# Setup of the edge scale on the Vector engine, and the scaling of the first gathered source tile

A Trainium2 kernel in raw Bass, reviewed for correctness before it was run.

## The reference

~~~python
import numpy as np
import jax
import jax.numpy as jnp
def _softmax(x, axis=-1):
    return jax.nn.softmax(x, axis=axis)
def _gelu(x):
    return jax.nn.gelu(x, approximate=True)
def _silu(x):
    return jax.nn.silu(x)
def _sigmoid(x):
    return jax.nn.sigmoid(x)
def _layernorm(x, axis=-1, eps=1e-05):
    m = jnp.mean(x, axis=axis, keepdims=True)
    v = jnp.var(x, axis=axis, keepdims=True)
    return (x - m) / jnp.sqrt(v + eps)
def _scatter_add(tgt, idx, src, axis=0):
    return tgt.at[idx].add(src)
def _segment_sum(src, seg, n):
    return jax.ops.segment_sum(src, seg, n)
kernel_name = 'mk_gnn_resnorm_d2_gnn_r64_18499d'
def setup_inputs(seed: int=0):
    np.random.seed(seed)
    _w = jnp.asarray
    def _rec_inputs():
        import jax
        import jax.numpy as jnp
        _gk = jax.random.key(seed)
        x = -0.000202 + 1 * jax.random.normal(jax.random.fold_in(_gk, 1), (50000, 128), jnp.float32)
        src = jax.random.randint(jax.random.fold_in(_gk, 2), (12500,), 0, 50000, jnp.int32)
        dst = jnp.minimum((50000 * jax.random.uniform(jax.random.fold_in(_gk, 3), (12500,)) ** 2.0).astype(jnp.int32), 49999)
        _o = jnp.argsort(dst, stable=True)
        src = src[_o]
        dst = dst[_o]
        edge_type_16 = jax.random.randint(jax.random.fold_in(_gk, 12), (12500,), 0, 16, jnp.int32)
        edge_weight = jax.random.uniform(jax.random.fold_in(_gk, 13), (12500,), jnp.float32, 0.0, 0.999998)
        return (x, src, dst, edge_type_16, edge_weight)
    x, src, dst, edge_type_16, edge_weight = _rec_inputs()
    def _L0_gnn_setup():
        import jax, jax.numpy as jnp
        import numpy as np
        N = 50000
        E = 9375
        C_IN = 128
        C_OUT = 128
        LN_EPS = 1e-05
        def layer_norm(h, gamma, beta):
            mu = jnp.mean(h, axis=-1, keepdims=True)
            var = jnp.var(h, axis=-1, keepdims=True)
            return (h - mu) * jax.lax.rsqrt(var + LN_EPS) * gamma + beta
        key = jax.random.key(seed)
        ks = jax.random.split(key, 8)
        x = jax.random.normal(ks[0], (N, C_IN), dtype=jnp.float32)
        edge_index = jax.random.randint(ks[1], (2, E), 0, N, dtype=jnp.int64)
        edge_weight = jax.random.uniform(ks[2], (E,), dtype=jnp.float32)
        lim1 = 1.0 / np.sqrt(C_IN)
        pool_w = jax.random.uniform(ks[3], (C_IN, C_IN), minval=-lim1, maxval=lim1, dtype=jnp.float32)
        pool_b = jax.random.uniform(ks[4], (C_IN,), minval=-lim1, maxval=lim1, dtype=jnp.float32)
        lim2 = 1.0 / np.sqrt(2 * C_IN)
        final_w = jax.random.uniform(ks[5], (2 * C_IN, C_OUT), minval=-lim2, maxval=lim2, dtype=jnp.float32)
        final_b = jax.random.uniform(ks[6], (C_OUT,), minval=-lim2, maxval=lim2, dtype=jnp.float32)
        return {'x': x, 'edge_index': edge_index, 'edge_weight': edge_weight, 'pool_w': pool_w, 'pool_b': pool_b, 'ln_pool_g': jnp.ones((C_IN,), jnp.float32), 'ln_pool_b': jnp.zeros((C_IN,), jnp.float32), 'final_w': final_w, 'final_b': final_b, 'ln_final_g': jnp.ones((C_OUT,), jnp.float32), 'ln_final_b': jnp.zeros((C_OUT,), jnp.float32), 'coeff_raw': jnp.float32(0.5)}
    _L0_gnn_all = _L0_gnn_setup()
    _L0_gnn_in = {k: v for k, v in _L0_gnn_all.items() if k in ('pool_w', 'pool_b', 'ln_pool_g', 'ln_pool_b', 'final_w', 'final_b', 'ln_final_g', 'ln_final_b', 'coeff_raw')}
    del _L0_gnn_all
    def _L1_gnn_setup():
        import jax, jax.numpy as jnp
        import numpy as np
        N = 100000
        E = 25000
        IN_CH = 128
        OUT_CH = 128
        NUM_REL = 16
        NUM_BASES = 8
        key = jax.random.key(seed)
        k1, k2, k3, k4, k5, k6 = jax.random.split(key, 6)
        x = jax.random.normal(k1, (N, IN_CH), dtype=jnp.float32)
        edge_index = jax.random.randint(k2, (2, E), 0, N, dtype=jnp.int64)
        edge_type = jax.random.randint(k3, (E,), 0, NUM_REL, dtype=jnp.int64)
        wscale = np.sqrt(6.0 / (IN_CH + OUT_CH)).astype(np.float32)
        weight = jax.random.uniform(k4, (NUM_BASES + 1, IN_CH, OUT_CH), dtype=jnp.float32, minval=-wscale, maxval=wscale)
        cscale = np.sqrt(6.0 / (NUM_REL + NUM_BASES)).astype(np.float32)
        comp = jax.random.uniform(k5, (NUM_REL, NUM_BASES), dtype=jnp.float32, minval=-cscale, maxval=cscale)
        bias = jnp.zeros((OUT_CH,), dtype=jnp.float32)
        return {'x': x, 'weight': weight, 'comp': comp, 'bias': bias, 'edge_index': edge_index, 'edge_type': edge_type, 'num_nodes': N}
    _L1_gnn_all = _L1_gnn_setup()
    _L1_gnn_in = {k: v for k, v in _L1_gnn_all.items() if k in ('weight', 'comp', 'bias')}
    del _L1_gnn_all
    return {'x': x, 'src': src, 'dst': dst, 'edge_type_16': edge_type_16, 'edge_weight': edge_weight, 'L0_gnn_pool_w': _L0_gnn_in['pool_w'], 'L0_gnn_pool_b': _L0_gnn_in['pool_b'], 'L0_gnn_ln_pool_g': _L0_gnn_in['ln_pool_g'], 'L0_gnn_ln_pool_b': _L0_gnn_in['ln_pool_b'], 'L0_gnn_final_w': _L0_gnn_in['final_w'], 'L0_gnn_final_b': _L0_gnn_in['final_b'], 'L0_gnn_ln_final_g': _L0_gnn_in['ln_final_g'], 'L0_gnn_ln_final_b': _L0_gnn_in['ln_final_b'], 'L0_gnn_coeff_raw': _L0_gnn_in['coeff_raw'], 'L1_gnn_weight': _L1_gnn_in['weight'], 'L1_gnn_comp': _L1_gnn_in['comp'], 'L1_gnn_bias': _L1_gnn_in['bias']}
def reference(x, src, dst, edge_type_16, edge_weight, L0_gnn_pool_w, L0_gnn_pool_b, L0_gnn_ln_pool_g, L0_gnn_ln_pool_b, L0_gnn_final_w, L0_gnn_final_b, L0_gnn_ln_final_g, L0_gnn_ln_final_b, L0_gnn_coeff_raw, L1_gnn_weight, L1_gnn_comp, L1_gnn_bias):
    import jax
    import jax.numpy as jnp
    def _L0_gnn_ref(x, edge_index, edge_weight, pool_w, pool_b, ln_pool_g, ln_pool_b, final_w, final_b, ln_final_g, ln_final_b, coeff_raw):
        import jax, jax.numpy as jnp
        import numpy as np
        N = 50000
        E = 9375
        C_IN = 128
        C_OUT = 128
        LN_EPS = 1e-05
        def layer_norm(h, gamma, beta):
            mu = jnp.mean(h, axis=-1, keepdims=True)
            var = jnp.var(h, axis=-1, keepdims=True)
            return (h - mu) * jax.lax.rsqrt(var + LN_EPS) * gamma + beta
        src, dst = (edge_index[0], edge_index[1])
        coeff = jax.nn.softplus(coeff_raw)
        edge_features = x[src] * (1.0 + coeff * edge_weight[:, None])
        pooled = edge_features @ pool_w + pool_b
        pooled = jax.nn.relu(layer_norm(pooled, ln_pool_g, ln_pool_b))
        aggregate = jax.ops.segment_max(pooled, dst, num_segments=x.shape[0])
        aggregate = jnp.maximum(aggregate, 0.0)
        h = jnp.concatenate([x, aggregate], axis=-1)
        h = h @ final_w + final_b
        return jax.nn.relu(layer_norm(h, ln_final_g, ln_final_b))
    def _L1_gnn_ref(x, weight, comp, bias, edge_index, edge_type, num_nodes):
        import jax, jax.numpy as jnp
        import numpy as np
        N = 100000
        E = 25000
        IN_CH = 128
        OUT_CH = 128
        NUM_REL = 16
        NUM_BASES = 8
        src = edge_index[0]
        dst = edge_index[1]
        num_bases = comp.shape[1]
        coeff = comp[edge_type]
        msg = x[src]
        aggs = [jax.ops.segment_sum(msg * coeff[:, b:b + 1], dst, num_segments=num_nodes) for b in range(num_bases)]
        agg = jnp.stack(aggs, axis=1)
        deg = jax.ops.segment_sum(jnp.ones((src.shape[0],), dtype=x.dtype), dst, num_segments=num_nodes)
        agg = agg / jnp.maximum(deg, 1.0)[:, None, None]
        feat = jnp.concatenate([agg.reshape(num_nodes, -1), x], axis=1)
        out = feat @ weight.reshape(-1, weight.shape[-1]) + bias
        return out
    edge_index = jnp.stack([src, dst])
    x = _layernorm(x + _L0_gnn_ref(x, edge_index, edge_weight, L0_gnn_pool_w, L0_gnn_pool_b, L0_gnn_ln_pool_g, L0_gnn_ln_pool_b, L0_gnn_final_w, L0_gnn_final_b, L0_gnn_ln_final_g, L0_gnn_ln_final_b, L0_gnn_coeff_raw), axis=-1)
    x = _layernorm(x + _L1_gnn_ref(x, L1_gnn_weight, L1_gnn_comp, L1_gnn_bias, edge_index, edge_type_16, 50000), axis=-1)
    return x
_drawn_inputs = setup_inputs
def setup_inputs(seed=0):
    import zlib
    import numpy as np
    out = dict(_drawn_inputs(seed))
    spreads = {'L0_gnn_ln_pool_g': (1.0, 0.2),
     'L0_gnn_ln_pool_b': (0.0, 0.62),
     'L0_gnn_ln_final_g': (1.0, 0.2),
     'L0_gnn_ln_final_b': (0.0, 0.1),
     'L1_gnn_bias': (0.0, 0.1)}
    factors = {'edge_weight': 8.0, 'L0_gnn_pool_b': 5.554}
    for name, (base, spread) in spreads.items():
        noise = np.random.default_rng([zlib.crc32(name.encode()), seed]).standard_normal(out[name].shape)
        drawn = base * np.exp(spread * noise) if base else spread * noise
        out[name] = jnp.asarray(drawn.astype(out[name].dtype))
    for name, factor in factors.items():
        out[name] = (out[name] * factor).astype(out[name].dtype)
    return out
~~~

## The kernel before

This version passed the check below.

Parts that the change does not touch are left out, as marked.

~~~python
from contextlib import ExitStack
import concourse.bass as bass
from concourse import mybir
P = 128
CH = 4
SRC = CH
NB = 8
REL = 16
PARTS = 3
LN_EPS = 1e-5
SKIP = 1 << 20
SLOTS = 4
UNROLL = 2 * SLOTS
TYPE_TILES = 2 * SLOTS
PAIR = 2
ALU = mybir.AluOpType
ACT = mybir.ActivationFunctionType
F32 = mybir.dt.float32
BF16 = mybir.dt.bfloat16
I32 = mybir.dt.int32
U32 = mybir.dt.uint32
U8 = mybir.dt.uint8
AX_X = mybir.AxisListType.X
# ... lines 24 to 27 left out
class Chain:
# ... lines 29 to 36 left out
    def link(self, ins):
        self.need(self.mark(ins))
def run_steps(eng, plan, step, chain=None, marks=()):
    marks = list(marks)
    for first, last, unrolled in plan:
# ... lines 42 to 56 left out
def gnn_kernel(nc, x, src_cols, dst_cols, dst_next_cols, dst_rows, dst_prev_rows, type_line,
               weight_cols, pool_w, pool_b, ln_pool_g, ln_pool_b, final_w, final_b, ln_final_g, ln_final_b,
               coeff_raw, weight, comp, bias, out):
    N, D = x.shape
    TILES = src_cols.shape[1]
    EP = TILES * P
    ROWS = CH * P
    DENSE = -(-N // ROWS)
    TAIL = (N - (DENSE - 1) * ROWS) // CH
    EDGE = -(-TILES // CH)
    GROUPS = DENSE + EDGE
    LAST_TILES = TILES - (EDGE - 1) * CH
    PAIRS = TILES // PAIR
    assert DENSE == TILES and D == P and (N - (DENSE - 1) * ROWS) % CH == 0 and TILES % PAIR == 0
    LAST_A = GROUPS + 6
    LOOP_A = 3 * SLOTS
    LOOP_A_END = LOOP_A + (DENSE - 2 - LOOP_A) // UNROLL * UNROLL
    LOOP_E = -(-(DENSE + 7) // SLOTS) * SLOTS
    LOOP_E_END = LOOP_E + (GROUPS - 1 - LOOP_E) // SLOTS * SLOTS
    PLAN_A = [(0, LOOP_A - 1, 0), (LOOP_A, LOOP_A_END - 1, UNROLL), (LOOP_A_END, LOOP_E - 1, 0),
              (LOOP_E, LOOP_E_END - 1, SLOTS), (LOOP_E_END, LAST_A, 0)]
    LAST_C = PAIRS + 3
    LOOP_C = 2 * SLOTS
    LOOP_C_END = LOOP_C + (PAIRS - 2 - LOOP_C) // UNROLL * UNROLL
    PLAN_C = [(0, LOOP_C - 1, 0), (LOOP_C, LOOP_C_END - 1, UNROLL), (LOOP_C_END, LAST_C, 0)]
    x1_table = nc.dram_tensor("x1_table", [N, D], F32).ap()
    mask_line = nc.dram_tensor("mask_line", [1, TILES * P], U8).ap()
    x_dst_table = nc.dram_tensor("x_dst_table", [P, TILES * D], F32).ap()
    with ExitStack() as ctx:
        def sb(name, shape, dt=F32):
            return ctx.enter_context(nc.sbuf_tensor(name, shape, dt))
        def sem(name):
            return ctx.enter_context(nc.semaphore(name))
# ... lines 90 to 105 left out
        ones_sq = sb("ones_sq", [P, P])
        soft = sb("soft", [P, 7])
        src_i = sb("src_i", [P, TILES], I32)
        dst_i = sb("dst_i", [P, TILES], I32)
        dst_n = sb("dst_n", [P, TILES], I32)
        scat_i = sb("scat_i", [P, TILES], I32)
        same_next = sb("same_next", [P, TILES])
        e_scale = sb("e_scale", [P, TILES])
        e_weight = sb("e_weight", [P, TILES])
        inv_deg = sb("inv_deg", [P, TILES])
        same_prev = sb("same_prev", [P, EP], U8)
# ... lines 117 to 121 left out
        same_rows = sb("same_rows", [TILES, P], U8)
        rows = sb("rows", [P, SLOTS, CH + 1, D])
        x_dst = sb("x_dst", [P, SLOTS, D])
        xT = sb("xT", [P, 2, CH + 1, D])
# ... lines 126 to 137 left out
        x1 = work[:, 0:2 * CH, :].rearrange("p (b c) d -> p b c d", b=2)
        x1T = work[:, 2 * CH:4 * CH, :].rearrange("p (b c) d -> p b c d", b=2)
        hn = work[:, 4 * CH:8 * CH, :].rearrange("p (b c) d -> p b c d", b=4)
        agg_line = agg_all[:, :, :].rearrange("p t d -> p (t d)")
        types = y_root[0:PARTS * REL, 24 * D:24 * D + TYPE_TILES * P].bitcast(I32)
        def bias_rows(k, n):
            return y_root[0:PARTS, (12 + 2 * k) * D:(12 + 2 * k + n) * D].rearrange("p (v d) -> p v d", v=n)
        def bias_halves(k, n):
            return y_root[0:PARTS, (20 + k) * D:(20 + k) * D + n * D // 2].bitcast(BF16).rearrange("p (v d) -> p v d", v=n)
        seg = agg_now[0:TILES, :, :, :].rearrange("p b c d -> p (b c) d")
        prod = work[:, :, :].rearrange("p (b m t) d -> p b m t d", b=2, m=NB)
        sums = agg_now[:, 0, :, :].rearrange("p (b t) d -> p b t d", b=2)
        y_rows = agg_now[:, 1, :, :].rearrange("p (b t) d -> p b t d", b=2)
        ps = ctx.enter_context(nc.psum_tensor("ps", [P, 8, 512], F32))
        def banks(a, n):
            return ps[:, a:a + n, :].rearrange("p b n -> p (b n)")
        XT, H = banks(0, 2), [banks(2, 1), banks(3, 1)]
        VT, HE, PT = banks(4, 1), ps[:, 5, 0:D], ps[:, 5, D:2 * D]
        Y = [banks(6, 1), banks(7, 1)]
        CB = [banks(0, 2), banks(2, 2)]
        GT, MT, ST = banks(4, 1), [banks(5, 1), banks(6, 1)], banks(7, 1)
        names = ("first_in", "pool_in", "rest_in", "coeff_in", "e_weight_in", "vectors_in", "bases_in", "rows_of_dst_in", "index_in", "edges_in", "mask_made", "mask_stored",
                 "masks_in", "types_in", "onehot", "comp_ready", "const_ready", "ident_ready", "scat_ready",
                 "setup_dve", "bases_dve", "soft_dve", "soft_act", "pe_a", "act_a", "pe_b", "pe_e", "act_h", "dve_q", "act_q", "dve_m",
                 "dve_t", "dve_te", "pool_b", "pool_p", "pool_e", "e_ready", "dve_v", "dve_x", "pe_c", "pe_cp", "act_c", "dve_scan", "pe_d",
                 "act_y", "act_o", "dve_own", "deg_dve", "deg_pe", "root_centred", "col_sums", "root_ready", "c_own", "pe_g", "act_g",
                 "pe_cb", "dve_prod", "pe_m", "dve_y", "dve_sum", "pe_s", "dve_r", "act_r", "act_out")
        S = {n: sem(n) for n in names}
        def sems(name, n):
            return [sem(f"{name}{j}") for j in range(n)]
        rows_in, dst_in, src_in = sems("rows_in", SLOTS), sems("dst_in", SLOTS), sems("src_in", SLOTS)
        dst_stored = sems("dst_stored", SLOTS)
        x1_stored, x1_scattered, out_stored = sems("x1_stored", 2), sems("x1_scattered", 2), sems("out_stored", 2)
        x1_in, out_scattered = sems("x1_in", SLOTS), sems("out_scattered", SLOTS)
        full = (DENSE - 1) * ROWS
        x_groups, x1_groups, out_groups = (
            t[0:full, :].rearrange("(g p c) d -> g p (c d)", p=P, c=CH) for t in (x, x1_table, out))
        x_tail, x1_tail, out_tail = (t[full:N, :].rearrange("(p c) d -> p (c d)", c=CH) for t in (x, x1_table, out))
        W_TOP, W_POOL, W_BOT, W_ROOT, W_BASE = 0, 1, 2, 3, 4
        GAM_F, BET_F, GAM_P, BET_P = 3, 4, 5, 6
        N_CONST = 7
        TYPE_PARTS = -(-TILES // TYPE_TILES)
        EDG, RES, TOP, ROOT = 0, 1, CH + 1, 2 * CH + 1
        def cols(a, b):
            return slice(a * D, b * D)
        def is_group(c, k):
            return 0 <= c - k < GROUPS
        def is_dense(c, k):
            return 0 <= c - k < DENSE
# ... lines 187 to 193 left out
        def _(sp):
            def load(i, c):
                g, slot = SLOTS * i + c, c % SLOTS
                flat = rows[:, slot, 0:CH, :].rearrange("p c d -> p (c d)")
                if c == DENSE - 1:
                    into, of = flat[0:TAIL], x_tail
# ... lines 200 to 211 left out
            def step(i, c):
# ... lines 213 to 216 left out
                if c == 0:
# ... lines 218 to 220 left out
                    sp.wait_ge(S["mask_stored"], 16)
                    sp.dma_start(same_prev[:, :], mask_line.broadcast_to([P, EP])).then_inc(S["masks_in"], 16)
                if c == 1:
                    for w, ap in ((W_BOT, final_w[D:2 * D, :]), (W_ROOT, weight[NB])):
# ... lines 225 to 234 left out
                if is_group(c, -1) and c + 1 >= SLOTS:
                    sp.wait_ge(S["dve_v"], s - 2)
                    load(i, c + 1)
                if c % TYPE_TILES == 0 and is_tile(c, 0):
                    n = min(TYPE_TILES, TILES - c) if c + TYPE_TILES > LOOP_A_END else TYPE_TILES
                    need(sp, S["onehot"], s // SLOTS if isinstance(s, int) else i + c // SLOTS)
                    sp.dma_start(types[:, 0:n * P], type_line[:, bass.ds(s * P, n * P)]
                                 .broadcast_to([PARTS * REL, n * P])).then_inc(S["types_in"], 16)
                if is_dense(c, 7):
                    sp.wait_ge(S["act_o"], s - 6)
# ... lines 245 to 248 left out
                if is_dense(c, 4):
                    sp.wait_ge(S["dve_x"], s - 3)
                    b_ = x1[:, b, :, :].rearrange("p c d -> p (c d)")
                    tail = c - 4 == DENSE - 1
# ... lines 253 to 256 left out
        def _(pool):
# ... lines 258 to 264 left out
                      allow_small_or_imprecise_dtypes=True).then_inc(S["const_ready"], 1)
            pool.memset(agg_all[:, TILES:EDGE * CH, :], 0.0).then_inc(S["const_ready"], 1)
            pool.memset(carry[:, :, :], 0.0).then_inc(S["const_ready"], 1)
            pool.wait_ge(S["const_ready"], N_CONST)
            pool.affine_select(out=ident[:, :], in_=zero[:, :], compare_op=ALU.not_equal, fill=1.0, base=0,
                               pattern=[[-1, P]], channel_multiplier=1).then_inc(S["ident_ready"], 1)
            pool.wait_ge(S["index_in"], 16 * 2)
            last_node = pool.to_reg(N - 1)
            def indirect(*args):
                return pool.indirect_dma_start(*args, bounds_check=last_node, oob_is_err=False)
            def by(columns, t):
                return bass.IndirectOffsetOnAxis(ap=columns[:, t:t + 1].bitcast(U32), axis=0)
            def gather(rows_of, table, columns, t):
                return pool.indirect_dma_start(rows_of, None, table, by(columns, t))
            def gather_src(t):
                slot = t % SLOTS
                gather(rows[:, slot, SRC, :], x[:, :], src_i, t).then_inc(src_in[slot], 16)
            def gather_dst(t):
                slot = t % SLOTS
                indirect(x_dst[:, slot, :], None, x[:, :], by(dst_i, t)).then_inc(dst_in[slot], 16)
            def scale_src(t):
                slot = t % SLOTS
                pool.wait_ge(src_in[slot], 16 * (t // SLOTS + 1))
                r = rows[:, slot, SRC, :]
                pool.tensor_tensor(r, r, e_scale[:, t:t + 1].broadcast_to([P, D]), ALU.mult).then_inc(S["pool_e"], 1)
            for t in range(2):
                gather_src(t)
                gather_dst(t)
            pool.wait_ge(S["e_ready"], 1)
            scale_src(0)
            def step(s):
                b = s % 2
                if is_tile(s, -2):
                    t = s + 2
                    need(pool, S["pe_a"], s - 1)
                    gather_src(t)
                    if t >= SLOTS:
                        pool.wait_ge(dst_stored[t % SLOTS], 16 * since(0, t, t % SLOTS, SLOTS))
                    gather_dst(t)
                if is_tile(s, -1):
                    scale_src(s + 1)
                if s == 2:
                    pool.wait_ge(S["vectors_in"], 16 * 4)
                if is_dense(s, 2):
                    pool.wait_ge(S["dve_t"], s - 1)
                    h = hn[:, (s - 2) % SLOTS, :, :]
                    pool.tensor_tensor(h, h, vec_raw[:, BET_F:BET_F + 1, :].broadcast_to([P, CH, D]),
                                       ALU.add).then_inc(S["pool_b"], 1)
                if is_tile(s, 2):
                    pool.wait_ge(S["dve_te"], s - 1)
                    q = pooled[:, b, :]
                    pool.tensor_tensor(q, q, vec_raw[:, BET_P, :], ALU.add).then_inc(S["pool_p"], 1)
                if is_group(s, 4) and not is_dense(s, 4):
                    d = s - 4 - DENSE
                    n = LAST_TILES if s - 4 == GROUPS - 1 else CH
                    if d == 0:
                        pool.wait_ge(S["scat_ready"], 1)
                        for j in range(2):
                            pool.wait_ge(x1_stored[j], 16 * (DENSE // 2))
                    pool.wait_ge(S["dve_x"], s - 3)
                    for m in range(n):
                        indirect(x1_table[:, :], by(scat_i, d * CH + m), x1[:, b, m, :], None) \
                            .then_inc(x1_scattered[b], 16)
            for s in range(LAST_A + 1):
# ... lines 329 to 335 left out
            def gather_x1(q):
                slot = q % SLOTS
                for n in range(PAIR):
                    gather(rows[:, slot, n, :], x1_table[:, :], src_i, q * PAIR + n) \
                        .then_inc(x1_in[slot], 16)
            for q in range(2):
                gather_x1(q)
            def step_c(s):
# ... lines 344 to 346 left out
                if 0 <= s - 4 < PAIRS:
                    pool.wait_ge(S["act_out"], s - 3)
                    for n in range(PAIR):
                        indirect(out[:, :], by(scat_i, (s - 4) * PAIR + n),
                                 outb[:, s % 2, PAIR * (s // 2 % 2) + n, :], None) \
                            .then_inc(out_scattered[s % SLOTS], 16)
            for s in range(LAST_C + 1):
# ... lines 354 to 357 left out
        def _(pe):
            pe.wait_ge(S["ident_ready"], 1)
            pe.wait_ge(S["const_ready"], N_CONST)
            def step(i, c):
# ... lines 362 to 367 left out
                if is_group(c, 1):
                    need(pe, S["dve_t"], s - 2)
                    pe.matmul(H[1 - b], ones3[:, :], bias3[:, :], start=True, stop=False, skip_group_check=True)
                    for m in range(CH):
# ... lines 372 to 379 left out
                if is_group(c, 5):
                    pe.wait_ge(S["dve_x"], s - 4)
                    need(pe, S["act_c"], s - 5)
                    for m in range(CH):
                        last = pe.transpose(VT[:, cols(m, m + 1)], x1[:, 1 - b, m, :], ident[:, :])
                    last.then_inc(S["pe_c"], 1)
                if is_group(c, 6):
                    pe.wait_ge(S["act_c"], s - 5)
                    need(pe, S["act_o"], s - 7)
                    for m in range(CH):
                        last = pe.matmul(Y[b][:, cols(m, m + 1)], x1T[:, b, m, :], w_cen[:, W_ROOT, :],
                                         start=True, stop=True, skip_group_check=True)
                    last.then_inc(S["pe_d"], 1)
                if is_tile(c, 2):
                    pe.wait_ge(S["dve_te"], s - 1)
                if is_tile(c, 3):
                    pe.wait_ge(S["pool_p"], s - 2)
                    need(pe, S["dve_scan"], s - 3)
                    pe.transpose(PT, pooled[:, 1 - b, :], ident[:, :]).then_inc(S["pe_cp"], 1)
                if is_tile(c, 1):
                    pe.matmul(HE, ones3[:, :], pool_bias3[:, :], start=True, stop=False, skip_group_check=True)
                    pe.matmul(HE, xT[:, 1 - b, SRC, :], w_cen[:, W_POOL, :],
                              start=False, stop=True, skip_group_check=True).then_inc(S["pe_e"], 1)
                if is_group(c, 0):
                    need(pe, S["act_a"], s)
                    pe.wait_ge(rows_in[slot], 16 * since(i, c + SLOTS, slot, SLOTS))
                    if is_tile(c, 0):
                        pe.wait_ge(S["pool_e"], s + 1)
                    for m in range(CH + 1 if is_tile(c, 0) else CH):
                        last = pe.transpose(XT[:, cols(m, m + 1)], rows[:, slot, m, :], ident[:, :])
                    last.then_inc(S["pe_a"], 1)
                if c in beside:
                    beside[c]()
            def ends():
                pe.wait_ge(S["deg_dve"], 1)
                pe.matmul(GT[0:1, 0:TILES], seg[:, 1, P - 1:P], ident[0:TILES, 0:TILES], start=True, stop=True)
                pe.matmul(GT[0:1, P:P + TILES], seg[:, 2, P - 1:P], ident[0:TILES, 0:TILES], start=True, stop=True) \
                    .then_inc(S["deg_pe"], 1)
            def carries():
                pe.wait_ge(S["deg_dve"], 2)
                pe.matmul(GT[0:TILES, 0:1], carry[0:1, 2, 0:TILES], one[0:1, 0:1], start=True, stop=True) \
                    .then_inc(S["deg_pe"], 1)
            def to_columns():
                pe.wait_ge(S["deg_dve"], 3)
                pe.transpose(GT[:, 0:TILES], seg[:, 4, :], ident[0:TILES, 0:TILES]).then_inc(S["deg_pe"], 1)
            def root_column_sums():
                pe.wait_ge(S["deg_dve"], 4)
                pe.wait_ge(S["root_centred"], 1)
                pe.matmul(GT[:, 0:D], ones_sq[:, :], w_cen[:, W_ROOT, :], start=True, stop=True) \
                    .then_inc(S["col_sums"], 1)
            beside = {1: ends, 2: carries, 3: to_columns, 4: root_column_sums}
            run_steps(pe, PLAN_A, step)
            pe.wait_ge(S["act_o"], GROUPS)
            pe.wait_ge(S["dve_scan"], TILES)
            pe.wait_ge(S["dve_t"], GROUPS)
            pe.wait_ge(S["onehot"], 2 * TYPE_PARTS)
            pe.wait_ge(S["comp_ready"], 1)
            def step_c(i, c):
# ... lines 438 to 447 left out
                if c < PAIRS:
                    need(pe, S["act_g"], s)
                    pe.wait_ge(x1_in[slot], 16 * PAIR * since(i, c + SLOTS, slot, SLOTS))
                    for n in range(PAIR):
                        last = pe.transpose(GT[:, cols(n, n + 1)], rows[:, slot, n, :], ident[:, :])
                    last.then_inc(S["pe_g"], 1)
                def coefficients(n):
# ... lines 455 to 471 left out
        def _(act):
            vectors = (final_b, bias, pool_b, ln_final_g, ln_final_b, ln_pool_g, ln_pool_b)
            def vector_in(v, landed):
                act.dma_start(vec_raw[:, v, :], vectors[v].broadcast_to([P, D])).then_inc(landed, 16)
            act.dma_start(soft[:, 0:1], coeff_raw.broadcast_to([P, 1])).then_inc(S["coeff_in"], 16)
            vector_in(0, S["first_in"])
            vector_in(2, S["pool_in"])
            act.dma_start(e_weight[:, :], weight_cols).then_inc(S["e_weight_in"], 16)
            for v in (GAM_F, GAM_P, BET_P, BET_F):
                vector_in(v, S["vectors_in"])
            act.wait_ge(S["soft_dve"], 1)
            nc.scalar.activation(soft[:, 2:3], soft[:, 1:2], ACT.Exp, scale=-1.0).then_inc(S["soft_act"], 1)
            act.wait_ge(S["soft_act"], 1)
            nc.scalar.activation(soft[:, 3:4], soft[:, 2:3], ACT.Ln, bias=1.0).then_inc(S["soft_act"], 1)
            nc.scalar.activation(soft[:, 6:7], soft[:, 2:3], ACT.Sqrt)
            def later_loads():
                vector_in(1, S["rest_in"])
# ... lines 489 to 491 left out
            def step(i, c):
                s = SLOTS * i + c
                b = c % 2
                if is_group(c, 1):
# ... lines 496 to 498 left out
                    if not is_dense(c, 1):
                        act.wait_ge(S["dve_scan"], TILES - 3 if c < DENSE + 3 else TILES)
                        nc.scalar.copy(agg_now[:, 1 - b, :, :], agg_all[:, bass.ds((s - 1 - DENSE) * CH, CH), :])
                    nc.scalar.copy(xT[:, 1 - b, 0:n, :].rearrange("p c d -> p (c d)"), XT[:, cols(0, n)]) \
# ... lines 503 to 505 left out
                if is_group(c, 6):
                    act.wait_ge(S["pe_c"], s - 5)
                    need(act, S["pe_d"], s - 7)
                    nc.scalar.activation(x1T[:, b, :, :].rearrange("p c d -> p (c d)"), VT, ACT.Identity,
                                         bias=one[:, 0:1]).then_inc(S["act_c"], 1)
                if 2 <= c <= GROUPS + 3:
                    act.wait_ge(S["dve_q"], s - 1)
# ... lines 513 to 523 left out
                elif is_group(c, 7):
                    act.wait_ge(S["pe_d"], s - 6)
                    nc.scalar.copy(y_root[:, bass.ds((s - 7 - DENSE) * CH * D, CH * D)], Y[1 - b]) \
                        .then_inc(S["act_o"], 1)
# ... lines 528 to 535 left out
                if is_dense(c, 6):
                    act.wait_ge(S["pe_d"], s - 5)
                    squared(Y[b], 1).then_inc(S["act_y"], 1)
            run_steps(act, PLAN_A, step)
# ... lines 540 to 560 left out
        def _(dve):
# ... lines 562 to 565 left out
            def centre(to, of, mean):
                n = to.shape[1]
                own.link(dve.tensor_reduce(mean, of, AX_X, ALU.add))
                own.link(dve.tensor_scalar(mean, mean, 1.0 / D, None, ALU.mult))
                own.mark(dve.tensor_tensor(to, of, mean.unsqueeze(2).broadcast_to([P, n, D]), ALU.subtract))
            dve.wait_ge(S["const_ready"], N_CONST)
            for k in (1, 2):
                own.mark(dve.tensor_scalar(part_mask[:, 0, k:k + 1], part_id[:, :], float(k), -1.0, ALU.is_ge, ALU.mult))
            def comp_masks():
                own.mark(dve.tensor_scalar(part_mask[:, 1, 0:1], part_id[:, :], float(REL), None, ALU.is_lt))
                own.mark(dve.tensor_scalar(part_mask[:, 1, 2:3], part_id[:, :], float(2 * REL), None, ALU.is_ge))
                own.link(dve.tensor_scalar(part_mask[:, 1, 1:2], part_id[:, :], float(REL), None, ALU.is_ge))
                own.link(dve.tensor_tensor(part_mask[:, 1, 1:2], part_mask[:, 1, 1:2], part_mask[:, 1, 2:3],
                                           ALU.subtract))
            def split3(value, parts, rem, masks, n):
                own.link(dve.tensor_copy(parts[0], value))
                own.link(dve.tensor_tensor(rem[0], value, parts[0], ALU.subtract))
                own.link(dve.tensor_copy(parts[1], rem[0]))
                own.link(dve.tensor_tensor(rem[1], rem[0], parts[1], ALU.subtract))
                own.link(dve.tensor_copy(parts[2], rem[1]))
                own.link(dve.tensor_scalar(rem[0], parts[0], masks[0:n, 0:1], None, ALU.mult))
                for k in range(1, PARTS):
                    own.link(dve.scalar_tensor_tensor(rem[0], parts[k], masks[0:n, k:k + 1], rem[0],
                                                      ALU.mult, ALU.add))
            def split_bias(n):
                whole, less, last = (bias_rows(k, n) for k in range(3))
                high, mid = (bias_halves(k, n) for k in range(2))
                own.link(dve.tensor_copy(high, whole))
                own.link(dve.scalar_tensor_tensor(less, high, part_mask[0:PARTS, 0, 1:2], whole, ALU.mult, ALU.add))
                own.link(dve.tensor_copy(mid, less))
                own.link(dve.scalar_tensor_tensor(last, mid, part_mask[0:PARTS, 0, 2:3], less, ALU.mult, ALU.add))
                return last
            dve.wait_ge(S["coeff_in"], 16)
            own.link(dve.tensor_scalar(soft[:, 4:5], soft[:, 0:1], -1.0, None, ALU.mult))
            dve.tensor_tensor(soft[:, 1:2], soft[:, 0:1], soft[:, 4:5], ALU.max).then_inc(S["soft_dve"], 1)
            dve.wait_ge(S["first_in"], 16 * 2)
            centre(vec_cen[:, 0:1, :], vec_raw[:, 0:1, :], row_mean[:, 12:13])
            centre(w_cen[:, 0:1, :], w_raw[:, 0:1, :], row_mean[:, 0:1])
            own.link(dve.tensor_copy(bias_rows(0, 1)[:, 0, :], vec_cen[0:PARTS, 0, :]))
            dve.tensor_copy(bias3[:, :].rearrange("p (c d) -> p c d", c=CH), split_bias(1).broadcast_to([PARTS, CH, D])) \
                .then_inc(S["setup_dve"], 1)
            dve.wait_ge(S["rows_of_dst_in"], 16 * 2)
            dve.tensor_tensor(same_rows[:, :], d_cur[:, :], d_prev[:, :], ALU.is_equal).then_inc(S["mask_made"], 1)
            dve.wait_ge(S["pool_in"], 16 * 2)
            centre(vec_cen[:, 2:3, :], vec_raw[:, 2:3, :], row_mean[:, 14:15])
            own.need(own.count)
            own.link(dve.tensor_copy(bias_rows(0, 1)[:, 0, :], vec_cen[0:PARTS, 2, :]))
            own.mark(dve.tensor_copy(pool_bias3[:, :], split_bias(1)[:, 0, :]))
            own.link(dve.tensor_reduce(row_mean[:, 1:2], w_raw[:, 1:2, :], AX_X, ALU.add))
            own.link(dve.tensor_scalar(row_mean[:, 1:2], row_mean[:, 1:2], 1.0 / D, None, ALU.mult))
            dve.tensor_tensor(w_cen[:, 1:2, :], w_raw[:, 1:2, :], row_mean[:, 1:2].unsqueeze(2).broadcast_to([P, 1, D]),
                              ALU.subtract).then_inc(S["setup_dve"], 1)
            dve.wait_ge(S["soft_act"], 2)
            dve.wait_ge(S["e_weight_in"], 16)
            own.link(dve.tensor_scalar(soft[:, 5:6], soft[:, 0:1], 0.0, soft[:, 3:4], ALU.max, ALU.add))
            dve.tensor_scalar(e_scale[:, :], e_weight[:, :], soft[:, 5:6], 1.0, ALU.mult, ALU.add) \
                .then_inc(S["e_ready"], 1)
            same, pos, run, deg = (seg[:, k, :] for k in (0, 1, 2, 3))
            def runs_in_rows():
                own.link(dve.tensor_tensor(same, d_cur[:, :], d_prev[:, :], ALU.is_equal))
                own.mark(dve.tensor_tensor_scan(run, same, same, 1.0, ALU.mult, ALU.min))
                own.link(dve.tensor_copy(deg, same))
                own.link(dve.memset(deg[:, 0:1], 0.0))
                dve.tensor_tensor_scan(pos, deg, deg, 0.0, ALU.mult, ALU.add).then_inc(S["deg_dve"], 1)
            def bottom_and_root():
                dve.wait_ge(S["rest_in"], 16 * 3)
                own.link(dve.tensor_tensor(w_raw[:, W_ROOT, :], w_raw[:, W_ROOT, :], ident[:, :], ALU.add))
                centre(vec_cen[:, 1:2, :], vec_raw[:, 1:2, :], row_mean[:, 13:14])
                own.link(dve.tensor_reduce(row_mean[:, W_BOT:W_ROOT + 1], w_raw[:, W_BOT:W_ROOT + 1, :], AX_X, ALU.add))
                own.link(dve.tensor_scalar(row_mean[:, W_BOT:W_ROOT + 1], row_mean[:, W_BOT:W_ROOT + 1], 1.0 / D, None,
                                           ALU.mult))
                dve.tensor_tensor(w_cen[:, W_BOT:W_ROOT + 1, :], w_raw[:, W_BOT:W_ROOT + 1, :],
                                  row_mean[:, W_BOT:W_ROOT + 1].unsqueeze(2).broadcast_to([P, 2, D]),
                                  ALU.subtract).then_inc(S["root_centred"], 1)
            def root_with_bias():
                dve.wait_ge(S["col_sums"], 1)
                root = w_cen[:, W_ROOT, :]
                own.link(dve.scalar_tensor_tensor(root, GT[:, 0:D], -1.0 / D, root, ALU.mult, ALU.add))
                dve.scalar_tensor_tensor(root, vec_cen[:, 1, :], 1.0 / D, root, ALU.mult, ALU.add) \
                    .then_inc(S["root_ready"], 1)
            def degrees_and_root():
# ... lines 647 to 649 left out
            def tile_ends():
                dve.wait_ge(S["deg_pe"], 1)
                own.mark(dve.tensor_scalar(carry[:, 0, 0:TILES], GT[0:1, 0:TILES], 1.0, None, ALU.add))
                own.link(dve.tensor_copy(carry[:, 1, 0:TILES], GT[0:1, P:P + TILES]))
                dve.tensor_tensor_scan(carry[:, 2, 1:TILES], carry[:, 1, 0:TILES - 1], carry[:, 0, 0:TILES - 1], 0.0,
                                       ALU.mult, ALU.add).then_inc(S["deg_dve"], 1)
            def inverse_degrees():
                dve.wait_ge(S["deg_pe"], 2)
                own.link(dve.tensor_copy(carry_col[:, :], GT[0:TILES, 0:1]))
                own.link(dve.scalar_tensor_tensor(pos, run, carry_col[:, 0:1], pos, ALU.mult, ALU.add))
                own.link(dve.tensor_scalar(deg, pos, 1.0, None, ALU.add))
                dve.reciprocal(seg[:, 4, :], deg).then_inc(S["deg_dve"], 1)
            def degree_columns():
# ... lines 663 to 667 left out
                dve.scalar_tensor_tensor(scat_i[:, :], same_next[:, :], float(SKIP), dst_i[:, :],
                                         ALU.mult, ALU.add).then_inc(S["scat_ready"], 1)
            def columns_and_ids():
                degree_columns()
# ... lines 672 to 675 left out
            def basis_coefficients():
                split3(comp_raw[:, :], [comp_split[:, k, :] for k in range(PARTS)],
                       [comp_rest[:, k, :] for k in range(2)], part_mask[:, 1, :], K3)
                dve.tensor_copy(comp_rep[:, :, :], comp_rest[:, 0, :].unsqueeze(2).broadcast_to([K3, NB, P])) \
                    .then_inc(S["comp_ready"], 1)
            def relation_ids():
                comp_masks()
                own.link(dve.tensor_scalar(rel_id[:, :], part_mask[0:K3, 1, 1:2], -float(REL), part_id[0:K3, :],
                                           ALU.mult, ALU.add))
                own.link(dve.scalar_tensor_tensor(rel_id[:, :], part_mask[0:K3, 1, 2:3], -float(2 * REL),
                                                  rel_id[:, :], ALU.mult, ALU.add))
            def one_hot(i, c):
                s = SLOTS * i + c
                n = min(TYPE_TILES, TILES - c) if c + TYPE_TILES > LOOP_A_END else TYPE_TILES
                dve.wait_ge(S["types_in"], 8 * i + 16 * (c // TYPE_TILES + 1))
                dve.tensor_scalar(onehot[:, bass.ds(s * P, n * P)], types[:, 0:n * P], rel_id[:, 0:1], None,
                                  ALU.is_equal).then_inc(S["onehot"], 2)
            beside = {0: runs_in_rows, 1: tile_ends, 2: degrees_and_root, 3: columns_and_ids, 4: root_with_bias,
                      5: bases, GROUPS + 3: basis_coefficients}
            def moments(a, b):
                me, m2e, mo, m2o = (bn[:, a:b, k] for k in (1, 2, 4, 5))
                at = own.mark(dve.tensor_tensor(st[:, 0, a:b], me, mo, ALU.subtract))
                own.mark(dve.scalar_tensor_tensor(st[:, 1, a:b], m2e, D * LN_EPS, m2o, ALU.add, ALU.add))
                return at
            def spread(a, b):
                return own.mark(dve.scalar_tensor_tensor(st[:, 2, a:b], st[:, 0, a:b], 0.25, st[:, 0, a:b],
                                                         ALU.mult, ALU.mult))
            def variance(a, b):
                return own.mark(dve.scalar_tensor_tensor(st[:, 5, a:b], st[:, 1, a:b], 1.0 / D, st[:, 2, a:b],
                                                         ALU.mult, ALU.add))
            dve.wait_ge(S["vectors_in"], 16 * 4)
            def step(i, c):
# ... lines 708 to 712 left out
                if is_tile(c, 4):
                    if c == 4:
                        dve.wait_ge(S["masks_in"], 16)
                    dve.wait_ge(S["pe_cp"], s - 3)
                    need(dve, S["dve_scan"], s - 4)
                    first = 0.0 if c == 4 else agg_line[:, bass.ds((s - 4) * P - 1, 1)]
                    dve.tensor_tensor_scan(agg_line[:, bass.ds((s - 4) * P, P)], same_prev[:, bass.ds((s - 4) * P, P)],
                                           PT, first, ALU.mult, ALU.max).then_inc(S["dve_scan"], 1)
                if 2 <= c <= GROUPS + 3:
                    own.need(own.count)
# ... lines 723 to 738 left out
                if is_group(c, 3):
                    if is_dense(c, 3):
                        dve.wait_ge(S["pool_b"], s - 2)
                    h = hn[:, (c - 3) % SLOTS, :, :].rearrange("p c d -> p (c d)")
                    dve.scalar_tensor_tensor(h, h, 0.0, rows[:, (c - 3) % SLOTS, 0:CH, :].rearrange("p c d -> p (c d)"),
                                             ALU.max, ALU.add).then_inc(S["dve_v"], 1)
                    own.need(read_at)
                    dve.wait_ge(S["dve_v"], s - 2)
                    for m in range(CH):
                        own.mark(dve.bn_stats(bn[:, RES + m, :], hn[:, (c - 3) % SLOTS, m, :]))
                if 2 <= c <= GROUPS + 3:
                    dve.wait_ge(S["act_q"], s - 1)
                if is_tile(c, 2):
                    need(dve, S["pe_cp"], s - 3)
                    dve.scalar_tensor_tensor(pooled[:, b, :], HE, st[:, 7, EDG:EDG + 1],
                                             vec_raw[:, GAM_P, :], ALU.mult, ALU.mult).then_inc(S["dve_te"], 1)
                if is_group(c, 4):
                    dve.scalar_tensor_tensor(st[:, 3, TOP:TOP + CH], st[:, 3, RES:TOP], -0.5, st[:, 7, RES:TOP],
                                             ALU.mult, ALU.mult).then_inc(S["dve_m"], 1)
                if is_group(c, 2):
                    for m in range(CH):
# ... lines 760 to 762 left out
                        if m < CH - 1:
                            own.mark(last)
                    last.then_inc(S["dve_t"], 1)
                    if not is_dense(c, 2):
                        h = hn[:, (c - 2) % SLOTS, :, :]
                        dve.wait_ge(S["dve_t"], s - 1)
                        own.mark(dve.tensor_tensor(
                            h, h, vec_raw[:, BET_F:BET_F + 1, :].broadcast_to([P, CH, D]), ALU.add))
                if is_group(c, 4):
# ... lines 772 to 777 left out
                    for m in range(CH):
# ... lines 779 to 781 left out
                        if m < CH - 1:
                            own.mark(last)
                    last.then_inc(S["dve_x"], 1)
                if c % TYPE_TILES == SLOTS and is_tile(c, SLOTS):
                    one_hot(i, c - SLOTS)
# ... lines 787 to 838 left out
def kernel(x, src, dst, edge_type_16, edge_weight, L0_gnn_pool_w, L0_gnn_pool_b, L0_gnn_ln_pool_g,
# ... lines 840 to 845 left out
    N, E = x.shape[0], src.shape[0]
# ... lines 847 to 868 left out
    for name, a in arrays.items():
# ... lines 870 to 872 left out
        aps[name] = nc.dram_tensor(f"in_{name}", a.shape, mybir.dt.from_np(a.dtype), kind="ExternalInput").ap()
    aps["out"] = nc.dram_tensor("out_rows", x.shape, F32, kind="ExternalOutput").ap()
# ... lines 875 to 878 left out
~~~

## The change

The kernel multiplies each tile of source rows gathered from `x` by a per-edge scale before the Tensor engine transposes it. The change shortens the start of the pipeline: the Vector engine computes `e_scale` earlier in its setup and scales tile 0 itself, while Pool goes straight on to the next gathers and scales tiles 1 onwards. The semaphore `pool_e` becomes `scaled`, which counts finished tiles from either engine, so the Tensor engine still waits for `s + 1` before tile `s`.

~~~diff
--- before.py
+++ after.py
@@ -158,9 +158,9 @@
         GT, MT, ST = banks(4, 1), [banks(5, 1), banks(6, 1)], banks(7, 1)
         names = ("first_in", "pool_in", "rest_in", "coeff_in", "e_weight_in", "vectors_in", "bases_in", "rows_of_dst_in", "index_in", "edges_in", "mask_made", "mask_stored",
                  "masks_in", "types_in", "onehot", "comp_ready", "const_ready", "ident_ready", "scat_ready",
                  "setup_dve", "bases_dve", "soft_dve", "soft_act", "pe_a", "act_a", "pe_b", "pe_e", "act_h", "dve_q", "act_q", "dve_m",
-                 "dve_t", "dve_te", "pool_b", "pool_p", "pool_e", "e_ready", "dve_v", "dve_x", "pe_c", "pe_cp", "act_c", "dve_scan", "pe_d",
+                 "dve_t", "dve_te", "pool_b", "pool_p", "scaled", "e_ready", "dve_v", "dve_x", "pe_c", "pe_cp", "act_c", "dve_scan", "pe_d",
                  "act_y", "act_o", "dve_own", "deg_dve", "deg_pe", "root_centred", "col_sums", "root_ready", "c_own", "pe_g", "act_g",
                  "pe_cb", "dve_prod", "pe_m", "dve_y", "dve_sum", "pe_s", "dve_r", "act_r", "act_out")
         S = {n: sem(n) for n in names}
         def sems(name, n):
@@ -285,14 +285,13 @@
             def scale_src(t):
                 slot = t % SLOTS
                 pool.wait_ge(src_in[slot], 16 * (t // SLOTS + 1))
                 r = rows[:, slot, SRC, :]
-                pool.tensor_tensor(r, r, e_scale[:, t:t + 1].broadcast_to([P, D]), ALU.mult).then_inc(S["pool_e"], 1)
+                pool.tensor_tensor(r, r, e_scale[:, t:t + 1].broadcast_to([P, D]), ALU.mult).then_inc(S["scaled"], 1)
             for t in range(2):
                 gather_src(t)
                 gather_dst(t)
             pool.wait_ge(S["e_ready"], 1)
-            scale_src(0)
             def step(s):
                 b = s % 2
                 if is_tile(s, -2):
                     t = s + 2
@@ -403,9 +402,9 @@
                 if is_group(c, 0):
                     need(pe, S["act_a"], s)
                     pe.wait_ge(rows_in[slot], 16 * since(i, c + SLOTS, slot, SLOTS))
                     if is_tile(c, 0):
-                        pe.wait_ge(S["pool_e"], s + 1)
+                        pe.wait_ge(S["scaled"], s + 1)
                     for m in range(CH + 1 if is_tile(c, 0) else CH):
                         last = pe.transpose(XT[:, cols(m, m + 1)], rows[:, slot, m, :], ident[:, :])
                     last.then_inc(S["pe_a"], 1)
                 if c in beside:
@@ -603,8 +602,17 @@
             centre(w_cen[:, 0:1, :], w_raw[:, 0:1, :], row_mean[:, 0:1])
             own.link(dve.tensor_copy(bias_rows(0, 1)[:, 0, :], vec_cen[0:PARTS, 0, :]))
             dve.tensor_copy(bias3[:, :].rearrange("p (c d) -> p c d", c=CH), split_bias(1).broadcast_to([PARTS, CH, D])) \
                 .then_inc(S["setup_dve"], 1)
+            dve.wait_ge(S["soft_act"], 2)
+            dve.wait_ge(S["e_weight_in"], 16)
+            own.link(dve.tensor_scalar(soft[:, 5:6], soft[:, 0:1], 0.0, soft[:, 3:4], ALU.max, ALU.add))
+            dve.tensor_scalar(e_scale[:, :], e_weight[:, :], soft[:, 5:6], 1.0, ALU.mult, ALU.add) \
+                .then_inc(S["e_ready"], 1)
+            dve.wait_ge(S["e_ready"], 1)
+            dve.wait_ge(src_in[0], 16)
+            dve.tensor_scalar(rows[:, 0, SRC, :], rows[:, 0, SRC, :], e_scale[:, 0:1], None, ALU.mult) \
+                .then_inc(S["scaled"], 1)
             dve.wait_ge(S["rows_of_dst_in"], 16 * 2)
             dve.tensor_tensor(same_rows[:, :], d_cur[:, :], d_prev[:, :], ALU.is_equal).then_inc(S["mask_made"], 1)
             dve.wait_ge(S["pool_in"], 16 * 2)
             centre(vec_cen[:, 2:3, :], vec_raw[:, 2:3, :], row_mean[:, 14:15])
@@ -614,13 +622,8 @@
             own.link(dve.tensor_reduce(row_mean[:, 1:2], w_raw[:, 1:2, :], AX_X, ALU.add))
             own.link(dve.tensor_scalar(row_mean[:, 1:2], row_mean[:, 1:2], 1.0 / D, None, ALU.mult))
             dve.tensor_tensor(w_cen[:, 1:2, :], w_raw[:, 1:2, :], row_mean[:, 1:2].unsqueeze(2).broadcast_to([P, 1, D]),
                               ALU.subtract).then_inc(S["setup_dve"], 1)
-            dve.wait_ge(S["soft_act"], 2)
-            dve.wait_ge(S["e_weight_in"], 16)
-            own.link(dve.tensor_scalar(soft[:, 5:6], soft[:, 0:1], 0.0, soft[:, 3:4], ALU.max, ALU.add))
-            dve.tensor_scalar(e_scale[:, :], e_weight[:, :], soft[:, 5:6], 1.0, ALU.mult, ALU.add) \
-                .then_inc(S["e_ready"], 1)
             same, pos, run, deg = (seg[:, k, :] for k in (0, 1, 2, 3))
             def runs_in_rows():
                 own.link(dve.tensor_tensor(same, d_cur[:, :], d_prev[:, :], ALU.is_equal))
                 own.mark(dve.tensor_tensor_scan(run, same, same, 1.0, ALU.mult, ALU.min))
~~~

## The check

The check is the build for the chip, then a run in the instruction-level simulator with its race detector on. The run must end, and the outputs must be finite and agree with the reference within bounds. The ways it can end:

A. it passes
B. a data race: two accesses to the same memory (SBUF, PSUM or DRAM) that nothing orders, a PSUM bank conflict among them
C. a semaphore race: a wait that different increments can meet, or an increment or clear that is not ordered with a wait and can change what the wait sees
D. deadlock or hang: instructions wait on each other for ever, whether the build finds the cycle, the simulator stops, or the run times out
E. NaN or inf turns up in an output or on the way
F. wrong values: finite, but they differ from the reference by more than the check allows
G. a read of memory that was never written or still holds another tile's data, or an access out of bounds
H. the build refuses the kernel: no space, an operand or instruction that the hardware rules do not allow, or a check of the builder such as low-precision accumulation
I. the chip stops the program with an error

## The review, before the run

**Moved block.**
- `e_scale` needs `soft_act` at 2. ACT reaches that after `soft_dve`, which the Vector engine increments before the moved block.
- `e_weight_in` comes from a load that ACT issues before its first wait on the Vector engine. No cycle appears.
- `soft[:, 5:6]` is written under `own.link`, so the next instruction's scalar read is ordered.
- The bias scratch that `split_bias` reuses keeps its Vector order and its own waits. Safe.

**New Vector scaling.**
- `dve.wait_ge(S["e_ready"], 1)` closes the same-engine read of `e_scale`. The Trainium skill's VectorE page says the per-op DRAIN alone would not.
- `dve.wait_ge(src_in[0], 16)` covers the gather of tile 0. The next gather into slot 0 is tile 4, at Pool step 2, behind `pe_a` at 1.
- The gather that feeds `src_in[0]` is issued before Pool waits on `e_ready`, so there is no deadlock.
- The operands are `[P, D]` fp32 with a `[P, 1]` fp32 pointer scalar. Shape, dtype and arithmetic match Pool's product.

**Count of `scaled`.** With 12500 edges there are 98 tiles. The Vector engine adds 1. Pool adds 97, since `scale_src(s + 1)` starts at `s = 0` with tile 1. The total of 98 matches the last wait, so nothing hangs on the count.

**Who meets each wait.** This place deserves the least trust. Before the change, Pool alone incremented `pool_e`, in tile order, so value `s + 1` meant that tiles 0 to `s` were done. Now two engines increment `scaled`, and the value no longer names the tiles.

After `pool.wait_ge(S["e_ready"], 1)`, Pool enters step 0. There `need(pool, S["pe_a"], s - 1)` asks for -1, which cannot hold it. Pool issues the two gathers for tile 2, waits for `src_in[1]` at 16, scales tile 1 and increments `scaled`.

The Vector engine, after the same `e_ready`, waits for `src_in[0]` and scales tile 0. No shown line orders Pool's first increment after the Vector engine's. `src_in[0]` and `src_in[1]` belong to separate indirect DMAs, and the Trainium skill's DMA page says that issue order does not order completion.

The Tensor engine at tile 0 waits for `pe.wait_ge(S["scaled"], s + 1)`, which is 1. Pool's increment for tile 1 can meet it while `rows[:, 0, SRC, :]` is still unscaled or being written. The transpose of that slot is then unordered with the Vector write.

Step 1 is no better. Pool asks for `pe_a` at 0 and can scale tile 2, so `scaled` can reach 2 from tiles 1 and 2 alone. Only step 2 asks for `pe_a` at 1, and that may already rest on the wrong increment.

In likely timing the Vector engine wins: it has one short instruction, while Pool first issues two indirect gathers. The values would then probably be right, but a detector judges ordering rather than luck. The wait for 1 can be met by two unordered increments from different engines.

Other semaphores fed by several queues, such as `first_in` and `pool_in`, are awaited at their full total in the lines shown, so they lack this ambiguity. A separate semaphore for the Vector engine's tile 0, with Pool's count shifted by one, would remove it. So would making Pool wait for `scaled` at 1 before `scale_src(1)`.

**Rest.** PSUM banks, layouts and loop plans are untouched. Pool's later reads of `e_scale` still stand behind `e_ready`. No new uninitialised read appears.

Chances: A 10%, B 9%, C 76%, D 2%, E 0.5%, F 1%, G 0.5%, H 0.8%, I 0.2%.

Forecast: C

## The result

The version failed with a semaphore race.

~~~text
SemaphoreRace: PE (I-2324) waits for semaphore $135 scaled >= 1, which can be met by DVE (I-6342) (incremented it to 1) and also by Pool (I-544) (incremented it to 2): on hardware the wait may pass after either.
~~~

## The repair

A later version passed the same check. Against the failing version:

~~~diff
--- before.py
+++ after.py
@@ -153,19 +153,19 @@
             return ps[:, a:a + n, :].rearrange("p b n -> p (b n)")
         XT, H = banks(0, 2), [banks(2, 1), banks(3, 1)]
         VT, HE, PT = banks(4, 1), ps[:, 5, 0:D], ps[:, 5, D:2 * D]
         Y = [banks(6, 1), banks(7, 1)]
         CB = [banks(0, 2), banks(2, 2)]
         GT, MT, ST = banks(4, 1), [banks(5, 1), banks(6, 1)], banks(7, 1)
         names = ("first_in", "pool_in", "rest_in", "coeff_in", "e_weight_in", "vectors_in", "bases_in", "rows_of_dst_in", "index_in", "edges_in", "mask_made", "mask_stored",
                  "masks_in", "types_in", "onehot", "comp_ready", "const_ready", "ident_ready", "scat_ready",
                  "setup_dve", "bases_dve", "soft_dve", "soft_act", "pe_a", "act_a", "pe_b", "pe_e", "act_h", "dve_q", "act_q", "dve_m",
-                 "dve_t", "dve_te", "pool_b", "pool_p", "scaled", "e_ready", "dve_v", "dve_x", "pe_c", "pe_cp", "act_c", "dve_scan", "pe_d",
+                 "dve_t", "dve_te", "pool_b", "pool_p", "scaled", "first_scaled", "e_ready", "dve_v", "dve_x", "pe_c", "pe_cp", "act_c", "dve_scan", "pe_d",
                  "act_y", "act_o", "dve_own", "deg_dve", "deg_pe", "root_centred", "col_sums", "root_ready", "c_own", "pe_g", "act_g",
                  "pe_cb", "dve_prod", "pe_m", "dve_y", "dve_sum", "pe_s", "dve_r", "act_r", "act_out")
         S = {n: sem(n) for n in names}
         def sems(name, n):
             return [sem(f"{name}{j}") for j in range(n)]
         rows_in, dst_in, src_in = sems("rows_in", SLOTS), sems("dst_in", SLOTS), sems("src_in", SLOTS)
         dst_stored = sems("dst_stored", SLOTS)
         x1_stored, x1_scattered, out_stored = sems("x1_stored", 2), sems("x1_scattered", 2), sems("out_stored", 2)
         x1_in, out_scattered = sems("x1_in", SLOTS), sems("out_scattered", SLOTS)
@@ -397,19 +397,19 @@
                     pe.transpose(PT, pooled[:, 1 - b, :], ident[:, :]).then_inc(S["pe_cp"], 1)
                 if is_tile(c, 1):
                     pe.matmul(HE, ones3[:, :], pool_bias3[:, :], start=True, stop=False, skip_group_check=True)
                     pe.matmul(HE, xT[:, 1 - b, SRC, :], w_cen[:, W_POOL, :],
                               start=False, stop=True, skip_group_check=True).then_inc(S["pe_e"], 1)
                 if is_group(c, 0):
                     need(pe, S["act_a"], s)
                     pe.wait_ge(rows_in[slot], 16 * since(i, c + SLOTS, slot, SLOTS))
                     if is_tile(c, 0):
-                        pe.wait_ge(S["scaled"], s + 1)
+                        pe.wait_ge(*((S["first_scaled"], 1) if c == 0 else (S["scaled"], s)))
                     for m in range(CH + 1 if is_tile(c, 0) else CH):
                         last = pe.transpose(XT[:, cols(m, m + 1)], rows[:, slot, m, :], ident[:, :])
                     last.then_inc(S["pe_a"], 1)
                 if c in beside:
                     beside[c]()
             def ends():
                 pe.wait_ge(S["deg_dve"], 1)
                 pe.matmul(GT[0:1, 0:TILES], seg[:, 1, P - 1:P], ident[0:TILES, 0:TILES], start=True, stop=True)
                 pe.matmul(GT[0:1, P:P + TILES], seg[:, 2, P - 1:P], ident[0:TILES, 0:TILES], start=True, stop=True) \
@@ -605,19 +605,19 @@
                 .then_inc(S["setup_dve"], 1)
             dve.wait_ge(S["soft_act"], 2)
             dve.wait_ge(S["e_weight_in"], 16)
             own.link(dve.tensor_scalar(soft[:, 5:6], soft[:, 0:1], 0.0, soft[:, 3:4], ALU.max, ALU.add))
             dve.tensor_scalar(e_scale[:, :], e_weight[:, :], soft[:, 5:6], 1.0, ALU.mult, ALU.add) \
                 .then_inc(S["e_ready"], 1)
             dve.wait_ge(S["e_ready"], 1)
             dve.wait_ge(src_in[0], 16)
             dve.tensor_scalar(rows[:, 0, SRC, :], rows[:, 0, SRC, :], e_scale[:, 0:1], None, ALU.mult) \
-                .then_inc(S["scaled"], 1)
+                .then_inc(S["first_scaled"], 1)
             dve.wait_ge(S["rows_of_dst_in"], 16 * 2)
             dve.tensor_tensor(same_rows[:, :], d_cur[:, :], d_prev[:, :], ALU.is_equal).then_inc(S["mask_made"], 1)
             dve.wait_ge(S["pool_in"], 16 * 2)
             centre(vec_cen[:, 2:3, :], vec_raw[:, 2:3, :], row_mean[:, 14:15])
             own.need(own.count)
             own.link(dve.tensor_copy(bias_rows(0, 1)[:, 0, :], vec_cen[0:PARTS, 2, :]))
             own.mark(dve.tensor_copy(pool_bias3[:, :], split_bias(1)[:, 0, :]))
             own.link(dve.tensor_reduce(row_mean[:, 1:2], w_raw[:, 1:2, :], AX_X, ALU.add))
             own.link(dve.tensor_scalar(row_mean[:, 1:2], row_mean[:, 1:2], 1.0 / D, None, ALU.mult))
~~~

## Which parts matter

Each of these was run through the same check:

- only the part of the repair at lines 162 to 162 (from `"dve_t", "dve_te", "pool_b", "pool_p", "scaled", "e_ready", "dve_v", "`) of the failing version: failed with a semaphore race, as before
- the repair without its part at lines 406 to 406 (from `pe.wait_ge(S["scaled"], s + 1)`) of the failing version: failed with a data race ("RaceCondition: Single-core race (core 0) / READ(rows) without proper synchronization with prior op WRITE(rows) which is DVE instruction #22, but this READ is only synchronized with DVE instructions through #21. / Prior Instruction I-6342 : DVE TensorScalarPtr wait:S[src_in0]>=16 out=[dt.float32@rows_set+512:[[2560, 128], [1, 128]]] in=[dt.float32@rows_set+512:[[2560, 128], [1, 128]], dt.float32@e_scale_set:[[98, 128], [1, 1]]] op0=AluOpType.mult reverse0=False op1=AluOpType.bypass reverse1=False apply_transpose=False is_tensor_scalar_addr=False is_scalar")
- the repair without its part at lines 614 to 614 (from `.then_inc(S["scaled"], 1)`) of the failing version: deadlocked ("DeadlockException: Deadlock detected! / simulate(): machine quiescent with 20 timeline(s) still parked — deadlock: /   core 0 I-2324: parked on DeviceAcquire { device: Engine { engine: PE, component: WAIT_STAGE }, role: OTHER, parts: DeviceParts { mask: 65535, mode: 0 } }")

## Why

The fault is one semaphore, `scaled`, that two engines increment with nothing to order their first increments.

The Vector engine scales tile 0 with `dve.tensor_scalar(rows[:, 0, SRC, :], rows[:, 0, SRC, :], e_scale[:, 0:1], None, ALU.mult)` and adds 1 to `scaled`. Pool lost `scale_src(0)`, so its first increment of the same semaphore belongs to tile 1. The Tensor engine's `pe.wait_ge(S["scaled"], s + 1)` reads the value as a tile count.

The message names a wait for 1. Since `s + 1` is 1 only at `s = 0`, this is the wait before the transposes of tile 0. The increments follow in this way:

- After `e_ready`, the Vector engine waits only for `src_in[0]`, scales tile 0 and increments.
- After the same `e_ready`, Pool issues the gathers of tile 2, waits for `src_in[1]`, scales tile 1 and increments. At `s = 0` the call `need(pool, S["pe_a"], s - 1)` asks for -1, so the Tensor engine does not hold Pool back.
- In the simulated run the Vector engine came first and brought the value to 1, and Pool brought it to 2. No printed line forbids the other order, so either increment can meet the wait.

The count itself is sound: 1 from the Vector engine and 97 from Pool make 98, the last value awaited. What was lost is the meaning of each value. Before the change Pool alone incremented, in tile order.

The repair gives tile 0 its own semaphore. The Vector engine increments `first_scaled`, and the Tensor engine waits for it at `c == 0`. For later tiles it waits for `scaled` at `s`, because Pool's increment for tile t now brings `scaled` to t. Each of these two semaphores has a single incrementing engine, and tile 0 is ordered behind the write that scales it. This cures the fault rather than silencing the check.

The runs of parts show that the wait and the increment must change together:

- With only the new name in the list, the semaphore race stays.
- Without the changed wait, the Tensor engine still waits for `scaled` at 1, which only Pool's tile 1 can now meet. The tool reports a data race: a read of `rows` against the Vector write that waits on `src_in0`. That is the hazard behind the semaphore race. Taken further, this variant would want 98 from 97 increments; the data race came first, so that hang is not run.
- Without the changed increment, the waiter is the Tensor engine at tile 0, in its first step. The increment it needs should come from the Vector engine's scaling in setup, but that instruction still raises `scaled`. Nothing raises `first_scaled`, and I-2324 stays parked.

The earlier computation of `e_scale`, the added wait on `e_ready`, the removal of `scale_src(0)` and the rename from `pool_e` all survive the repair. They are not the fault by themselves.

The evidence does not settle whether the failing version would also draw a data race report if the semaphore race were ignored.

## On a chip

It could do harm: if Pool's increment for tile 1 arrives first, the Tensor engine may transpose slot 0 while tile 0 is unscaled or half scaled, and the messages of tile 0's edges could be wrong with no hang. This rests on the code and on the tool's remark that the wait may pass after either increment. No run on a chip is shown, and likely timing may hide it.

## The review in hindsight

The review forecast C and named the wait the tool names. The deciding step was "Pool's increment for tile 1 can meet it while `rows[:, 0, SRC, :]` is still unscaled or being written."

It got there by asking who can meet each value, after the total of 98 had already checked out. It then looked for a line that holds Pool's first increment behind the Vector engine's and found that `need(pool, S["pe_a"], s - 1)` asks for -1 at step 0.

It also expected the Vector engine to win in practice. The message agrees: in the simulated run the Vector engine's increment brought the value to 1 and Pool's brought it to 2.

Its first remedy, a separate semaphore with Pool's count shifted by one, is the repair that passed. Its second, making Pool wait for `scaled` at 1 before `scale_src(1)`, is not run. No real flaw shows in the part that decided the forecast.

## What to carry to other kernels

When one piece of a counted job moves to another engine, check every wait on the shared semaphore for which increments can meet it, not only whether the total is right. Short of the full total, a value can stop standing for a given tile when the order of the increments is not fixed; that one engine issued several DMAs does not fix the order of their increments. Where the order is not fixed, give the moved piece its own semaphore and change its increment, its wait and the remaining counts together. Here the increment without the wait gave a data race, and the wait without the increment gave a deadlock.
